# A change to a kernel

A Trainium2 kernel in raw Bass. Each change is traced through the code before it is run; then its result is given, and at the end why.

## The kernel

This version passes the check below.

~~~python
from contextlib import ExitStack
import concourse.bass as bass
from concourse import mybir
ALU = mybir.AluOpType
ACT = mybir.ActivationFunctionType
AX = mybir.AxisListType
F32 = mybir.dt.float32
F16 = mybir.dt.float16
ds = bass.ds
P = 128
EPS = 1e-5
TOPK = 2
def build(nc, x, Wq, bq, Wk, bk, Wv, bv, Wpos, Wf, bf, u, v, gamma, beta, W13, W2, Wr, peT, ident, sel, tri, out):
    B, S, D = x.shape
    H, HD = u.shape
    E, F, _ = W2.shape
    T = S // P
    GH = 4
    NG = H // GH
    N = B * NG
    U = GH * T
    FT = -(-F // P)
    FW = [min(P, F - P * f) for f in range(FT)]
    NU = B * E // N
    SCALE = 1.0 / float(D) ** 0.5
    SLOT = P // GH
    assert D == P and S == T * P and SLOT == 4 * HD and NU == 2 and E == 8 and NG == 4
    HIDDEN_AT = {0: (0, 0), 2: (0, 1), 5: (0, 2), 7: (1, 0), 10: (1, 1), 12: (1, 2)}
    DOWN_AT = {8: [(0, 0), (0, 1)], 9: [(0, 2), (0, 3)], 14: [(1, 0), (1, 1)], 15: [(1, 2), (1, 3)]}
    with ExitStack() as ctx:
        def sb(name, shape, dt=F32):
            return ctx.enter_context(nc.sbuf_tensor(name, shape, dt))
        def sem(name):
            return ctx.enter_context(nc.semaphore(name))
        scratch = nc.dram_tensor("scratch", [GH, S * (S + 1)], F32).ap()
        acc = sb("acc", [P, B, T, D])
        xnT = sb("xnT", [P, 2, B, S], F16)
        quT = sb("quT", [P, 2, B, S], F16)
        qvT = sb("qvT", [P, 2, B, S], F16)
        kT = sb("kT", [P, 2, B, S], F16)
        heads = sb("heads", [P, N, U * HD])
        vv = heads[:, :, :].bitcast(F16).rearrange("p n (c g k d) -> p n c g k d", c=T, g=GH, k=2)
        w13 = sb("w13", [P, 2, E, 2 * F], F16)
        w2 = sb("w2", [P, 2, E, FT, D], F16)
        pall = sb("pall", [P, NG, S], F16)
        idf = sb("idf", [P, P])
        selb = sb("selb", [P, 2, 2, NG, P], F16)
        cw = sb("cw", [P, B * T, E])
        wf_sb = sb("wf_sb", [P, D])
        sums = sb("sums", [P, 2, U])
        rs = sb("rs", [P, U])
        nmax = sb("nmax", [P, U])
        bdr = sb("bdr", [P, GH, T, S])
        bdw = sb("bdw", [P, 2, T, S + 1])
        qus = sb("qus", [P, S], F16)
        qvs = sb("qvs", [P, S], F16)
        ks = sb("ks", [P, S], F16)
        ps = sb("ps", [P, S], F16)
        PTh = sb("PTh", [P, 2, S], F16)
        PTl = sb("PTl", [P, 2, S], F16)
        tmp = sb("tmp", [P, U, HD])
        hb = sb("hb", [P, 2, S])
        hh = sb("hh", [P, FT, S], F16)
        hl = sb("hl", [P, FT, S], F16)
        bank = [ctx.enter_context(nc.psum_tensor(f"bank{i}", [P, 512], F32)) for i in range(8)]
        ac_ps, y_ps, bd_ps, tp_ps, x1_ps, x3_ps, misc = bank[0], bank[1], bank[2], bank[3:5], bank[5], bank[6], bank[7]
        bdr_f = bdr[:, :, :, :].rearrange("p a t s -> p (a t s)")
        xn1 = bdr_f[:, 0:2 * S].rearrange("p (r t d) -> p r t d", r=2, t=T)
        xn2 = bdr_f[:, 2 * S:4 * S].rearrange("p (r t d) -> p r t d", r=2, t=T)
        x2T = bdr_f[:, 4 * S:6 * S].rearrange("p (r s) -> p r s", r=2)
        bdw_f = bdw[:, :, :, :].rearrange("p a t s -> p (a t s)")
        wstage = bdw_f[:, 0:2 * 2 * F].rearrange("p (r f) -> p r f", r=2)
        w2stage = bdw_f[:, 4 * F:4 * F + 2 * FT * D].rearrange("p (r f d) -> p r f d", r=2, f=FT)
        Sb_f = bdr_f[:, 6 * S:8 * S]
        wq_sb, wk_sb, wv_sb, wp_sb = (Sb_f[:, i * D:(i + 1) * D] for i in range(4))
        pe_sb = Sb_f[:, 4 * D:4 * D + S]
        Pb_f = bdr_f[:, 8 * S:10 * S]
        rows = Pb_f[0:7, 0:D]
        bv_bc = Pb_f[:, D:2 * D]
        bf_bc = Pb_f[:, 2 * D:3 * D]
        cols = Pb_f[:, 3 * D:3 * D + 8]
        wr_f = Pb_f[:, 3 * D + 8:3 * D + 8 + E]
        mv1 = Pb_f[:, 3 * D + 32:3 * D + 32 + 2 * T].rearrange("p (t k) -> p t k", k=2)
        mv2 = Pb_f[:, 3 * D + 48:3 * D + 48 + 2 * T].rearrange("p (t k) -> p t k", k=2)
        st6 = Pb_f[:, 3 * D + 64:3 * D + 64 + 6 * T].rearrange("p (t k) -> p t k", k=6)
        sd1 = Pb_f[:, 3 * D + 96:3 * D + 96 + T]
        sd2 = Pb_f[:, 3 * D + 104:3 * D + 104 + T]
        rd1 = Pb_f[:, 3 * D + 112:3 * D + 112 + T]
        rd2 = Pb_f[:, 3 * D + 120:3 * D + 120 + T]
        tri_sb = Pb_f[:, 4 * D:4 * D + E * E].rearrange("p (e j) -> p e j", j=E)
        BT = B * T
        lg = Pb_f[:, 5 * D:5 * D + BT * E].rearrange("p (i e) -> p i e", e=E)
        wr_h = qus[:, 0:E]
        wr_l = qus[:, E:2 * E]
        pT_h, pT_l = qvs[:, :], ks[:, :]
        mx = hb[:, 0, 0:BT]
        den = hb[:, 0, 64:64 + BT]
        rden = hb[:, 0, 128:128 + BT]
        rank = hb[:, 1, 0:BT * E].rearrange("p (i e) -> p i e", e=E)
        cmp1 = bdr_f[:, 0:BT * E * E].rearrange("p (i e j) -> p i e j", e=E, j=E)
        cmp2 = bdw_f[:, 0:BT * E * E].rearrange("p (i e j) -> p i e j", e=E, j=E)
        aT = bdr[:, 0, 0:2, :]
        def j_ring(su, f):
            return (FT * su + f) % 2
        def v_part(b, c, k):
            return vv[:, ds(b * NG, NG), c, :, k, :] if not isinstance(b, int) else vv[:, b * NG:(b + 1) * NG, c, :, k, :]
        def v_rows(c):
            return hb[:, 0, c * D:(c + 1) * D].rearrange("p (n g d) -> p n g d", n=NG, g=GH)
        RA = 3
        LT, LL, LV = 2, 3, 4
        names = """v_hi v_lo thi ot ou c_in w_in0 w_in1 x_in w13_hi w13_lo w2_hi w2_lo
            rowsT cols_c cols_s wr_hi wr_lo p_mm p_hi p_lo p_rep p_all mask
            st ag ve sd rd nrm1 st2 ag2 ve2 sd2 rd2 nrm2 accd x1T xhi xlo x2Tm x2Tc qkv qu_hi qv_hi k_hi qu_lo qv_lo k_lo v_c lgm lgc
            route ex selq cwd
            zc qrep krep vrep qus_r ks_r qvs_r ps_r
            ac bd bdev ttr ex_d t te pv rsd oev x13 thd a_d h_d hhi hlo y accs
            met gath fT fTc fy fo""".split()
        s = {n: sem(n) for n in names}
        s_bdw = [sem("bd_written0"), sem("bd_written1")]
        s_bdr = [sem(f"bd_read{g}") for g in range(GH)]
        s_out = sem("out_written")
        s_w = [s["w_in0"], s["w_in1"]]
        NCONST = 17
        block = ctx.enter_context(nc.Block())
        def ge(eng, name, value):
            if isinstance(value, int) and value < 1:
                return
            eng.wait_ge(s[name] if isinstance(name, str) else name, value)
        def met(eng):
            eng.sem_inc(s["met"], 1)
        def hi_lo_terms(n):
            return [(0, 0), (0, 1), (1, 0), (1, 1)][:n]
        @block.sync
        def _(sp):
            sp.dma_start(acc[:, :, :, :].rearrange("p b t d -> p b (t d)"),
                         x.rearrange("b (p t) d -> p b (t d)", t=T)).then_inc(s["x_in"], 16)
            for r, a in enumerate((bq, bk, u, v, gamma, beta)):
                a1 = a.rearrange("h d -> (h d)") if len(a.shape) == 2 else a
                sp.dma_start(rows[r:r + 1, :], a1.rearrange("(a d) -> a d", a=1)).then_inc(s["c_in"], 16)
            sp.dma_start(rows[6:7, :], bq.rearrange("(a d) -> a d", a=1)).then_inc(s["c_in"], 16)
            for dst, a in ((wq_sb, Wq), (wk_sb, Wk), (wv_sb, Wv), (wp_sb, Wpos), (wf_sb[:, :], Wf), (wr_f, Wr),
                           (pe_sb, peT), (idf[:, :], ident), (selb[:, :, :, :, :], sel)):
                sp.dma_start(dst, a).then_inc(s["c_in"], 16)
            sp.dma_start(bv_bc, bv.partition_broadcast(P)).then_inc(s["c_in"], 16)
            sp.dma_start(bf_bc, bf.partition_broadcast(P)).then_inc(s["c_in"], 16)
            sp.dma_start(tri_sb.rearrange("p e j -> p (e j)"), tri.partition_broadcast(P)).then_inc(s["mask"], 16)
            for e in range(E):
                r = e % 2
                ge(sp, "w2_lo", e - 1)
                sp.dma_start(wstage[:, r, :], W13[e]).then_inc(s_w[r], 16)
                sp.dma_start(w2stage[:, r, 0:FT - 1, :],
                             W2[e, 0:(FT - 1) * P, :].rearrange("(f p) d -> p f d", p=P)).then_inc(s_w[r], 16)
                sp.dma_start(w2stage[0:FW[-1], r, FT - 1, :], W2[e, (FT - 1) * P:F, :]).then_inc(s_w[r], 16)
            def write_scores(n, g):
                ge(sp, "bdev", U * n + T * (g + 1))
                met(sp)
                if not isinstance(n, int) or n > 0:
                    ge(sp, s_bdr[g], 16 * n)
                    met(sp)
                sp.dma_start(scratch[g].rearrange("(p w) -> p w", p=P),
                             bdw[:, g % 2, :, :].rearrange("p t s -> p (t s)")).then_inc(s_bdw[g % 2], 16)
            def read_scores(n, g):
                ge(sp, s_bdw[g % 2], 16 * (2 * n + g // 2 + 1))
                met(sp)
                ge(sp, "t", U * (n - 1) + T * (g + 1))
                met(sp)
                sp.dma_start(bdr[:, g, :, :].rearrange("p t s -> p (t s)"),
                             scratch[g, S:S * (S + 1)].rearrange("(p w) -> p w", p=P)).then_inc(s_bdr[g], 16)
            ge(sp, "w2_lo", E)
            for g in range(GH):
                write_scores(0, g)
            ge(sp, "cwd", 1)
            for g in range(RA):
                read_scores(0, g)
            def body(n, last):
                for g in range(GH):
                    if g + RA < GH:
                        read_scores(n, g + RA)
                    elif not last:
                        read_scores(n + 1, g + RA - GH)
                    if not last:
                        write_scores(n + 1, g)
            body(0, False)
            with sp.Fori(1, N - 1) as n:
                body(n, False)
            body(N - 1, True)
            with sp.Fori(0, B) as b:
                sp.wait_ge(s["fo"], b + 1)
                met(sp)
                sp.dma_start(out[ds(b, 1)].rearrange("a (p t) d -> p (a t d)", t=T),
                             acc[:, ds(b, 1), :, :].rearrange("p a t d -> p (a t d)")).then_inc(s_out, 16)
            sp.wait_ge(s_out, 16 * B)
        @block.gpsimd
        def _(pool):
            for e in range(E):
                r = e % 2
                pool.wait_ge(s_w[r], 48 * (e // 2 + 1))
                pool.tensor_copy(w13[:, 0, e, :], wstage[:, r, :]).then_inc(s["w13_hi"], 1)
                pool.tensor_copy(w2[:, 0, e, 0:FT - 1, :], w2stage[:, r, 0:FT - 1, :]).then_inc(s["w2_hi"], 1)
                pool.tensor_copy(w2[0:FW[-1], 0, e, FT - 1, :], w2stage[0:FW[-1], r, FT - 1, :]).then_inc(s["w2_hi"], 1)
                pool.wait_ge(s["w13_hi"], e + 1)
                pool.tensor_tensor(w13[:, 1, e, :], wstage[:, r, :], w13[:, 0, e, :], ALU.subtract).then_inc(s["w13_lo"], 1)
                pool.wait_ge(s["w2_hi"], 2 * e + 2)
                pool.tensor_tensor(w2[:, 1, e, 0:FT - 1, :], w2stage[:, r, 0:FT - 1, :], w2[:, 0, e, 0:FT - 1, :],
                                   ALU.subtract)
                pool.wait_ge(s["w13_lo"], e + 1)
                pool.tensor_tensor(w2[0:FW[-1], 1, e, FT - 1, :], w2stage[0:FW[-1], r, FT - 1, :],
                                   w2[0:FW[-1], 0, e, FT - 1, :], ALU.subtract).then_inc(s["w2_lo"], 1)
            for b in range(B):
                pool.wait_ge(s["nrm1"], b + 1)
                pool.tensor_tensor(acc[:, b, :, :], acc[:, b, :, :],
                                   bf_bc.unsqueeze(1).broadcast_to([P, T, D]), ALU.add).then_inc(s["accd"], 1)
            pool.wait_ge(s["cwd"], 1)
            pool.memset(bdw[:, :, :, 0:1], 0.0).then_inc(s["zc"], 1)
            def copy_p(n):
                ge(pool, "p_all", NG)
                if not isinstance(n, int) or n > 0:
                    ge(pool, "bd", U * n)
                met(pool)
                pool.tensor_copy(ps[:, :], pall[:, ds(n % NG, 1), :].rearrange("p a s -> p (a s)")).then_inc(s["ps_r"], 1)
            def split_hidden(n, su, f):
                j = NU * FT * n + FT * su + f
                w = FW[f]
                ge(pool, "h_d", j + 1)
                ge(pool, "y", T * (NU * n + su))
                met(pool)
                pool.tensor_copy(hh[0:w, f, :], hb[0:w, j_ring(su, f), :]).then_inc(s["hhi"], 1)
                ge(pool, "hhi", j + 1)
                pool.tensor_tensor(hl[0:w, f, :], hb[0:w, j_ring(su, f), :], hh[0:w, f, :], ALU.subtract).then_inc(s["hlo"], 1)
            def body(n, last):
                for i in range(U):
                    if i in HIDDEN_AT:
                        split_hidden(n, *HIDDEN_AT[i])
                if not last:
                    copy_p(n + 2)
            copy_p(0)
            copy_p(1)
            body(0, False)
            with pool.Fori(1, N - 2) as n:
                body(n, False)
            body(N - 2, True)
            body(N - 1, True)
            def gather_heads(b, r):
                pool.wait_ge(s["oev"], N)
                ge(pool, "fT", b - r)
                met(pool)
                dst = (Pb_f if r else Sb_f)[:, 0:T * D].rearrange("p (t n m) -> p n t m", t=T, n=NG)
                for n in range(NG):
                    src = heads[:, ds(b * NG + n, 1), :].rearrange("p a m -> p (a m)")
                    ins = pool.tensor_copy(dst[:, n].rearrange("p t (g d) -> p t g d", d=HD),
                                           src.rearrange("p (g t d) -> p t g d", g=GH, t=T))
                ins.then_inc(s["gath"], 1)
            gather_heads(0, 0)
            gather_heads(1, 1)
            with pool.Fori(1, B // 2) as i:
                for r in range(2):
                    gather_heads(2 * i + r, r)
        @block.scalar
        def _(act):
            act.wait_ge(s["rowsT"], 1)
            act.activation(cols[:, 0:6], misc[:, 0:6], ACT.Copy).then_inc(s["cols_c"], 1)
            act.wait_ge(s["p_mm"], 1)
            act.activation(pT_h, bank[2][:, :], ACT.Copy).then_inc(s["p_hi"], 1)
            for g in range(NG):
                act.wait_ge(s["p_rep"], g + 1)
                act.activation(pall[:, g, :], bank[3 + g % 2][:, :], ACT.Copy).then_inc(s["p_all"], 1)
            act.wait_ge(s["cols_s"], 2)
            def batch(b, r):
                act.wait_ge(s["ve"], b + 1)
                act.activation(sd1, sd1, ACT.Sqrt).then_inc(s["sd"], 1)
                act.wait_ge(s["ve2"], b + 1)
                act.activation(sd2, sd2, ACT.Sqrt).then_inc(s["sd2"], 1)
                act.wait_ge(s["x1T"], b + 1)
                act.activation(xnT[:, 0, ds(b, 1), :].rearrange("p a s -> p (a s)"), bank[0][:, :],
                               ACT.Copy).then_inc(s["xhi"], 1)
                act.wait_ge(s["x2Tm"], b + 1)
                act.activation(x2T[:, r, :].rearrange("p (q t) -> p q t", t=T),
                               bank[1][:, :].rearrange("p (t q) -> p q t", t=T),
                               ACT.Identity, bias=cols[:, 5:6], scale=cols[:, 4:5]).then_inc(s["x2Tc"], 1)
                act.wait_ge(s["qkv"], 3 * b + 1)
                act.activation(quT[:, 0, ds(b, 1), :].rearrange("p a s -> p (a s)"), bank[3][:, :], ACT.Identity,
                               bias=cols[:, 6:7]).then_inc(s["qu_hi"], 1)
                act.activation(qvT[:, 0, ds(b, 1), :].rearrange("p a s -> p (a s)"), bank[3][:, :], ACT.Identity,
                               bias=cols[:, 7:8]).then_inc(s["qv_hi"], 1)
                act.wait_ge(s["qkv"], 3 * b + 2)
                act.activation(kT[:, 0, ds(b, 1), :].rearrange("p a s -> p (a s)"), bank[4][:, :], ACT.Identity,
                               bias=cols[:, 1:2]).then_inc(s["k_hi"], 1)
                for c in range(T):
                    act.wait_ge(s["v_c"], b + 1)
                    ins = act.activation(v_part(b, c, 0), v_rows(c), ACT.Copy)
                ins.then_inc(s["v_hi"], 1)
            batch(0, 0)
            batch(1, 1)
            with act.Fori(1, B // 2) as i:
                for r in range(2):
                    batch(2 * i + r, r)
            act.wait_ge(s["route"], 1)
            act.activation(lg, lg, ACT.Exp).then_inc(s["ex"], 1)
            def evac_qv(n):
                ge(act, "qrep", n + 1)
                act.activation(qvs[:, :].rearrange("p (t q) -> p t q", t=T),
                               bd_ps[:, :].rearrange("p (q t) -> p t q", t=T), ACT.Copy).then_inc(s["qvs_r"], 1)
            def evac_k(n):
                ge(act, "krep", n + 1)
                act.activation(ks[:, :], x3_ps[:, :], ACT.Copy).then_inc(s["ks_r"], 1)
            def evac_scores(n, i):
                g, t = divmod(i, T)
                if t == 0:
                    ge(act, s_bdw[g % 2], 16 * (2 * n + g // 2))
                ge(act, "bd", U * n + i + 1)
                act.activation(bdw[:, g % 2, t, 1:S + 1], bd_ps[:, :], ACT.Copy).then_inc(s["bdev"], 1)
            def softmax_exp(n, i):
                k = U * n + i
                ge(act, "ttr", k + 1)
                e = bdr[:, i // T, i % T, :]
                act.activation(e, e, ACT.Exp, bias=nmax[:, i:i + 1], scale=-1.0,
                               accum_out=sums[:, ds(n % 2, 1), i:i + 1].rearrange("p a b -> p (a b)")).then_inc(s["ex_d"], 1)
            def evac_hi(n, i):
                k = U * n + i
                ge(act, "t", k + 1)
                ge(act, "pv", k - 1)
                act.activation(PTh[:, i % 2, :], tp_ps[i % 2][:, :], ACT.Copy).then_inc(s["thi"], 1)
            def gate(n, su, f):
                j = NU * FT * n + FT * su + f
                w = FW[f]
                ge(act, "x13", j + 1)
                ge(act, "hlo", j - 1)
                act.activation(hb[0:w, j_ring(su, f), :], x1_ps[0:w, :], ACT.Tanh, scale=0.5).then_inc(s["thd"], 1)
            def body(n, first, last):
                for i in range(U):
                    if not last:
                        evac_scores(n + 1, i)
                    if i - 1 in HIDDEN_AT:
                        gate(n, *HIDDEN_AT[i - 1])
                    softmax_exp(n, i)
                    if i >= LT:
                        evac_hi(n, i - LT)
                    elif not first:
                        evac_hi(n - 1, U + i - LT)
                if not last:
                    evac_k(n + 1)
            act.wait_ge(s["zc"], 1)
            evac_qv(0)
            for i in range(U):
                evac_scores(0, i)
            evac_k(0)
            evac_qv(1)
            body(0, True, False)
            with act.Fori(1, N - 1) as n:
                evac_qv(n + 1)
                body(n, False, False)
            body(N - 1, False, True)
            for i in range(U - LT, U):
                evac_hi(N - 1, i)
            def evac_heads(b, r):
                ge(act, "fT", b + 1)
                ge(act, "fy", b - r)
                act.activation(aT[:, r, :], bank[0][:, :], ACT.Copy).then_inc(s["fTc"], 1)
            evac_heads(0, 0)
            evac_heads(1, 1)
            with act.Fori(1, B // 2) as i:
                for r in range(2):
                    evac_heads(2 * i + r, r)
        @block.tensor
        def _(pe):
            pe.wait_ge(s["c_in"], 16 * 18)
            pe.transpose(misc[:, 0:7], rows, idf[0:7, 0:7]).then_inc(s["rowsT"], 1)
            pe.matmul(bank[2][:, :], wp_sb, pe_sb, start=True, stop=True).then_inc(s["p_mm"], 1)
            pe.wait_ge(s["p_hi"], 1)
            pe.wait_ge(s["p_lo"], 1)
            for g in range(NG):
                ge(pe, "p_all", g - 1)
                for part, src in enumerate((pT_h, pT_l)):
                    mm = pe.matmul(bank[3 + g % 2][:, :], selb[:, 1, part, g, :], src, start=(part == 0), stop=(part == 1))
                mm.then_inc(s["p_rep"], 1)
            pe.wait_ge(s["p_all"], NG)
            pe.wait_ge(s["wr_lo"], 1)
            def batch(b, r):
                pe.wait_ge(s["nrm1"], b + 1)
                ge(pe, "xlo", b)
                for t in range(T):
                    mm = pe.transpose(bank[0][:, t * P:(t + 1) * P], xn1[:, r, t, :],
                                      idf[:, :])
                mm.then_inc(s["x1T"], 1)
                pe.wait_ge(s["nrm2"], b + 1)
                ge(pe, "x2Tc", b)
                for t in range(T):
                    mm = pe.transpose(bank[1][:, t * P:(t + 1) * P], xn2[:, r, t, :],
                                      idf[:, :])
                mm.then_inc(s["x2Tm"], 1)
                pe.wait_ge(s["x2Tc"], b + 1)
                xt = x2T[:, r, :]
                ge(pe, "qv_lo", b)
                pe.matmul(bank[3][:, :], wq_sb, xt, start=True, stop=True).then_inc(s["qkv"], 1)
                ge(pe, "k_lo", b)
                pe.matmul(bank[4][:, :], wk_sb, xt, start=True, stop=True).then_inc(s["qkv"], 1)
                ge(pe, "v_c", b)
                for c in range(T):
                    mm = pe.matmul(bank[5][:, c * D:(c + 1) * D],
                                   x2T[:, r, c * P:(c + 1) * P], wv_sb, start=True, stop=True)
                mm.then_inc(s["qkv"], 1)
                pe.wait_ge(s["xlo"], b + 1)
                terms = hi_lo_terms(4)
                for t in range(T):
                    for m, (a, w) in enumerate(terms):
                        mm = pe.matmul(misc[:, ds((b * T + t) * E, E)],
                                       xnT[:, a, ds(b, 1), t * P:(t + 1) * P].rearrange("p a s -> p (a s)"),
                                       wr_l if w else wr_h, start=(m == 0), stop=(m == 3))
                mm.then_inc(s["lgm"], 1)
            batch(0, 0)
            batch(1, 1)
            with pe.Fori(1, B // 2) as i:
                for r in range(2):
                    batch(2 * i + r, r)
            pe.wait_ge(s["lgc"], 1)
            pe.wait_ge(s["v_lo"], B)
            pe.wait_ge(s["k_lo"], B)
            pe.wait_ge(s["qv_lo"], B)
            pe.wait_ge(s["w2_lo"], E)
            def replicate(dst, src, pattern, n):
                for part in range(2):
                    mm = pe.matmul(dst[:, :], selb[:, pattern, part, ds(n % NG, 1), :].rearrange("p a m -> p (a m)"),
                                   src[:, part, ds(n // NG, 1), :].rearrange("p a s -> p (a s)"),
                                   start=(part == 0), stop=(part == 1))
                return mm
            def rep_qv(n):
                if not isinstance(n, int) or n > 0:
                    ge(pe, "bdev", U * n)
                replicate(bd_ps, qvT, 0, n).then_inc(s["qrep"], 1)
            def rep_qu_k(n):
                if not isinstance(n, int) or n > 0:
                    ge(pe, "h_d", NU * FT * n)
                replicate(x1_ps, quT, 0, n).then_inc(s["vrep"], 1)
                replicate(x3_ps, kT, 1, n).then_inc(s["krep"], 1)
            def position_scores(n, i):
                g, t = divmod(i, T)
                if i == 0:
                    ge(pe, "qvs_r", n + 1)
                    ge(pe, "ps_r", n + 1)
                ge(pe, "bdev", U * n + i)
                r = slice(SLOT * g, SLOT * (g + 1))
                pe.matmul(bd_ps[:, :], qvs[r, t * P:(t + 1) * P], ps[r, :], start=True, stop=True).then_inc(s["bd"], 1)
            def content_scores(n, i):
                g, t = divmod(i, T)
                if i == 0:
                    ge(pe, "qus_r", n + 1)
                    ge(pe, "ks_r", n + 1)
                ge(pe, "ttr", U * n + i)
                r = slice(SLOT * g, SLOT * (g + 1))
                pe.matmul(ac_ps[:, :], qus[r, t * P:(t + 1) * P], ks[r, :], start=True, stop=True).then_inc(s["ac"], 1)
            def transposes(n, i):
                k = U * n + i
                ge(pe, "ex_d", k + 1)
                ge(pe, "te", k - 1)
                for c in range(T):
                    mm = pe.transpose(tp_ps[i % 2][:, c * P:(c + 1) * P], bdr[:, i // T, i % T, c * P:(c + 1) * P], idf[:, :])
                mm.then_inc(s["t"], 1)
            def weighted_v(n, i):
                g, t = divmod(i, T)
                k = U * n + i
                ge(pe, "te", k + 1)
                if i == 0:
                    ge(pe, "oev", n)
                steps = [(c, pt) for c in range(T) for pt in (PTh, PTl)]
                for m, (c, pt) in enumerate(steps):
                    mm = pe.matmul(misc[:, i * 2 * HD:(i + 1) * 2 * HD], pt[:, i % 2, c * P:(c + 1) * P],
                                   vv[:, ds(n, 1), c, g, :, :].rearrange("p a k d -> p (a k d)"),
                                   start=(m == 0), stop=(m == len(steps) - 1))
                mm.then_inc(s["pv"], 1)
            def hidden(n, su, f):
                j = NU * FT * n + FT * su + f
                w = FW[f]
                ge(pe, "h_d", j)
                e, b = n // NG, NU * (n % NG) + su
                for dst, o in ((x1_ps, 0), (x3_ps, F)):
                    for m, (wp, xp) in enumerate(hi_lo_terms(3)):
                        mm = pe.matmul(dst[0:w, :],
                                       w13[:, wp, ds(e, 1), o + P * f:o + P * f + w].rearrange("p a m -> p (a m)"),
                                       xnT[:, xp, ds(b, 1), :].rearrange("p a s -> p (a s)"),
                                       start=(m == 0), stop=(m == 2))
                mm.then_inc(s["x13"], 1)
            def down(n, su, t):
                y = T * (NU * n + su) + t
                e = n // NG
                if t == 0:
                    ge(pe, "hlo", FT * (NU * n + su) + FT)
                    ge(pe, "accs", T * (NU * n + su))
                o = t * D
                steps = [(f, hp, wp) for f in range(FT) for hp, wp in hi_lo_terms(3)]
                for m, (f, hp, wp) in enumerate(steps):
                    w = FW[f]
                    h = (hl if hp else hh)[0:w, f, t * P:(t + 1) * P]
                    mm = pe.matmul(y_ps[:, o:o + D], h, w2[0:w, wp, ds(e, 1), f, :].rearrange("p a d -> p (a d)"),
                                   start=(m == 0), stop=(m == len(steps) - 1))
                mm.then_inc(s["y"], 1)
            def body(n, first, last):
                for i in range(U):
                    content_scores(n, i)
                    if not last:
                        position_scores(n + 1, i)
                    if i >= LV:
                        weighted_v(n, i - LV)
                    elif not first:
                        weighted_v(n - 1, U + i - LV)
                    if i >= LT:
                        transposes(n, i - LT)
                    elif not first:
                        transposes(n - 1, U + i - LT)
                    if i in HIDDEN_AT:
                        hidden(n, *HIDDEN_AT[i])
                    for su, t in DOWN_AT.get(i, []):
                        down(n, su, t)
                if not last:
                    rep_qu_k(n + 1)
            rep_qv(0)
            for i in range(U):
                position_scores(0, i)
            rep_qu_k(0)
            rep_qv(1)
            body(0, True, False)
            with pe.Fori(1, N - 1) as n:
                rep_qv(n + 1)
                body(n, False, False)
            body(N - 1, False, True)
            for i in range(U, U + LV):
                weighted_v(N - 1, i - LV)
                if i - LT < U:
                    transposes(N - 1, i - LT)
            pe.wait_ge(s["oev"], N)
            pe.wait_ge(s["accs"], N * NU * T)
            def project(b, r):
                pe.wait_ge(s["gath"], b + 1)
                ge(pe, "fTc", b)
                for t in range(T):
                    mm = pe.transpose(bank[0][:, t * P:(t + 1) * P], Sb_f[:, t * D:(t + 1) * D] if r == 0 else
                                      Pb_f[:, t * D:(t + 1) * D], idf[:, :])
                mm.then_inc(s["fT"], 1)
                pe.wait_ge(s["fTc"], b + 1)
                ge(pe, "fo", b)
                for t in range(T):
                    mm = pe.matmul(bank[2][:, t * D:(t + 1) * D], aT[:, r, t * P:(t + 1) * P], wf_sb[:, :],
                                   start=True, stop=True)
                mm.then_inc(s["fy"], 1)
            project(0, 0)
            project(1, 1)
            with pe.Fori(1, B // 2) as i:
                for r in range(2):
                    project(2 * i + r, r)
        @block.vector
        def _(dve):
            V = nc.vector
            dve.wait_ge(s["cols_c"], 1)
            V.tensor_tensor(cols[:, 6:7], cols[:, 0:1], cols[:, 2:3], ALU.add).then_inc(s["cols_s"], 1)
            V.tensor_tensor(cols[:, 7:8], cols[:, 0:1], cols[:, 3:4], ALU.add).then_inc(s["cols_s"], 1)
            V.tensor_copy(wr_h, wr_f).then_inc(s["wr_hi"], 1)
            dve.wait_ge(s["wr_hi"], 1)
            V.tensor_tensor(wr_l, wr_f, wr_h, ALU.subtract).then_inc(s["wr_lo"], 1)
            dve.wait_ge(s["p_hi"], 1)
            V.tensor_tensor(pT_l, bank[2][:, :], pT_h, ALU.subtract).then_inc(s["p_lo"], 1)
            dve.wait_ge(s["cols_s"], 2)
            dve.wait_ge(s["x_in"], 16)
            def norm_rows(b, src, dst, mv, sd, rd, s_st, s_ag, s_ve, s_sd, s_rd, s_nrm):
                ge(dve, s_ag, T * b)
                for t in range(T):
                    V.bn_stats(st6[:, t, :], src(t)).then_inc(s[s_st], 1)
                for t in range(T):
                    dve.wait_ge(s[s_st], T * b + t + 1)
                    met(dve)
                    V.bn_aggr(mv[:, t, :], st6[:, t, :]).then_inc(s[s_ag], 1)
                dve.wait_ge(s[s_ag], T * (b + 1))
                V.tensor_scalar(sd, mv[:, :, 1], EPS, None, ALU.add).then_inc(s[s_ve], 1)
                dve.wait_ge(s[s_sd], b + 1)
                V.reciprocal(rd, sd).then_inc(s[s_rd], 1)
                dve.wait_ge(s[s_rd], b + 1)
                for t in range(T):
                    ins = V.tensor_scalar(dst(t), src(t), mv[:, t, 0:1], rd[:, t:t + 1], ALU.subtract, ALU.mult)
                ins.then_inc(s[s_nrm], 1)
            def batch(b, ring):
                def tile_of(a, r):
                    return lambda t: a[:, r, t, :] if isinstance(r, int) else \
                        a[:, ds(r, 1), t, :].rearrange("p a d -> p (a d)")
                norm_rows(b, tile_of(acc, b), tile_of(xn1, ring), mv1, sd1, rd1, "st", "ag", "ve", "sd", "rd", "nrm1")
                dve.wait_ge(s["nrm1"], b + 1)
                norm_rows(b, tile_of(xn1, ring), tile_of(xn2, ring), mv2, sd2, rd2, "st2", "ag2", "ve2", "sd2", "rd2",
                          "nrm2")
                def low(name, dst, src, hi, bias, after, count):
                    dve.wait_ge(s[after], count)
                    one = lambda a: a[:, ds(b, 1), :].rearrange("p a s -> p (a s)")
                    if bias is None:
                        V.tensor_tensor(one(dst), src, one(hi), ALU.subtract).then_inc(s[name], 1)
                    else:
                        V.scalar_tensor_tensor(out=one(dst), in0=src, scalar=bias, in1=one(hi), op0=ALU.add,
                                               op1=ALU.subtract).then_inc(s[name], 1)
                low("xlo", xnT[:, 1], bank[0][:, :], xnT[:, 0], None, "xhi", b + 1)
                low("qu_lo", quT[:, 1], bank[3][:, :], quT[:, 0], cols[:, 6:7], "qv_hi", b + 1)
                low("qv_lo", qvT[:, 1], bank[3][:, :], qvT[:, 0], cols[:, 7:8], "qv_hi", b + 1)
                low("k_lo", kT[:, 1], bank[4][:, :], kT[:, 0], cols[:, 1:2], "k_hi", b + 1)
                dve.wait_ge(s["qkv"], 3 * b + 3)
                ge(dve, "v_lo", b)
                V.tensor_tensor(hb[:, 0, :].rearrange("p (c d) -> p c d", c=T),
                                bank[5][:, :].rearrange("p (c d) -> p c d", c=T),
                                bv_bc.unsqueeze(1).broadcast_to([P, T, D]), ALU.add).then_inc(s["v_c"], 1)
                dve.wait_ge(s["v_hi"], b + 1)
                for c in range(T):
                    ins = V.tensor_tensor(v_part(b, c, 1), v_rows(c), v_part(b, c, 0), ALU.subtract)
                ins.then_inc(s["v_lo"], 1)
            batch(0, 0)
            batch(1, 1)
            with dve.Fori(1, B // 2) as i:
                for r in range(2):
                    batch(2 * i + r, r)
            chain = [0]
            def step(ins):
                ins.then_inc(s["selq"], 1)
                chain[0] += 1
                dve.wait_ge(s["selq"], chain[0])
            dve.wait_ge(s["lgm"], B)
            dve.wait_ge(s["mask"], 16)
            V.tensor_copy(lg, misc[:, 0:BT * E].rearrange("p (i e) -> p i e", e=E)).then_inc(s["lgc"], 1)
            dve.wait_ge(s["lgc"], 1)
            step(V.tensor_reduce(mx, lg, AX.X, ALU.max))
            V.tensor_tensor(lg, lg, mx.unsqueeze(2).broadcast_to([P, BT, E]), ALU.subtract).then_inc(s["route"], 1)
            dve.wait_ge(s["ex"], 1)
            dve.wait_ge(s["w2_lo"], E)
            pj = lg.unsqueeze(2).broadcast_to([P, BT, E, E])
            pi = lg.unsqueeze(3).broadcast_to([P, BT, E, E])
            step(V.tensor_tensor(cmp1, pj, pi, ALU.is_gt))
            step(V.tensor_tensor(cmp2, pj, pi, ALU.is_equal))
            step(V.tensor_tensor(cmp2, cmp2, tri_sb.unsqueeze(1).broadcast_to([P, BT, E, E]), ALU.mult))
            step(V.tensor_tensor(cmp1, cmp1, cmp2, ALU.add))
            step(V.tensor_reduce(rank, cmp1, AX.X, ALU.add))
            step(V.tensor_scalar(rank, rank, float(TOPK), 0.5, ALU.is_lt, ALU.mult))
            step(V.tensor_tensor(rank, rank, lg, ALU.mult))
            step(V.tensor_reduce(den, rank, AX.X, ALU.add))
            step(V.tensor_scalar(den, den, 2.0, None, ALU.mult))
            step(V.reciprocal(rden, den))
            V.tensor_tensor(cw[:, :, :], rank, rden.unsqueeze(2).broadcast_to([P, BT, E]), ALU.mult).then_inc(s["cwd"], 1)
            dve.wait_ge(s["accd"], B)
            dve.wait_ge(s["cwd"], 1)
            def evac_qu(n):
                ge(dve, "vrep", n + 1)
                V.tensor_copy(qus[:, :].rearrange("p (t q) -> p t q", t=T),
                              x1_ps[:, :].rearrange("p (q t) -> p t q", t=T)).then_inc(s["qus_r"], 1)
            def add_scores(n, i):
                g, t = divmod(i, T)
                k = U * n + i
                ge(dve, "ac", k + 1)
                if t == 0:
                    ge(dve, s_bdr[g], 16 * (n + 1))
                ge(dve, "ex_d", k - U + 1) if not isinstance(n, int) or n > 0 else None
                met(dve)
                V.tensor_tensor_reduce(out=bdr[:, g, t, :], in0=ac_ps[:, :], in1=bdr[:, g, t, :],
                                       scale=-SCALE, scalar=3.0e38, op0=ALU.add, op1=ALU.min,
                                       accum_out=nmax[:, i:i + 1]).then_inc(s["ttr"], 1)
            def evac_T(n, i):
                k = U * n + i
                ge(dve, "thi", k + 1)
                ge(dve, "pv", k - 1)
                V.tensor_tensor(PTl[:, i % 2, :], tp_ps[i % 2][:, :], PTh[:, i % 2, :], ALU.subtract).then_inc(s["te"], 1)
            def evac_out(n):
                ge(dve, "pv", U * (n + 1))
                V.reciprocal(rs[:, :], sums[:, ds(n % 2, 1), :].rearrange("p a i -> p (a i)")).then_inc(s["rsd"], 1)
                ge(dve, "rsd", n + 1)
                o = misc[:, 0:U * 2 * HD].rearrange("p (i k d) -> p i k d", k=2, d=HD)
                w = rs[:, :].unsqueeze(2).broadcast_to([P, U, HD])
                out_n = heads[:, ds(n, 1), :].rearrange("p a m -> p (a m)").rearrange("p (i d) -> p i d", d=HD)
                V.tensor_copy(tmp[:, :, :], o[:, :, 1, :]).then_inc(s["ot"], 1)
                ge(dve, "ot", n + 1)
                V.tensor_tensor(tmp[:, :, :], o[:, :, 0, :], tmp[:, :, :], ALU.add).then_inc(s["ou"], 1)
                ge(dve, "ou", n + 1)
                V.tensor_tensor(out_n, tmp[:, :, :], w, ALU.mult).then_inc(s["oev"], 1)
            def hidden(n, su, f):
                j = NU * FT * n + FT * su + f
                w = FW[f]
                ge(dve, "thd", j + 1)
                h = hb[0:w, j_ring(su, f), :]
                V.scalar_tensor_tensor(out=h, in0=h, scalar=1.0, in1=x1_ps[0:w, :], op0=ALU.add,
                                       op1=ALU.mult).then_inc(s["a_d"], 1)
                ge(dve, "a_d", j + 1)
                V.tensor_tensor(h, h, x3_ps[0:w, :], ALU.mult).then_inc(s["h_d"], 1)
            def add_expert(n, su, t):
                y = T * (NU * n + su) + t
                e, b = n // NG, NU * (n % NG) + su
                ge(dve, "y", T * (NU * n + su + 1))
                ge(dve, "accs", y)
                a = acc[:, ds(b, 1), t, :].rearrange("p a d -> p (a d)")
                V.scalar_tensor_tensor(out=a, in0=y_ps[:, t * D:(t + 1) * D],
                                       scalar=cw[:, ds(b * T + t, 1), ds(e, 1)].rearrange("p a e -> p (a e)"),
                                       in1=a, op0=ALU.mult, op1=ALU.add).then_inc(s["accs"], 1)
            def body(n, first, last):
                for i in range(U + 1):
                    if i < U:
                        if i == LV and not first:
                            evac_out(n - 1)
                        add_scores(n, i)
                        if i >= LL:
                            evac_T(n, i - LL)
                        elif not first:
                            evac_T(n - 1, U + i - LL)
                    if i - 1 in HIDDEN_AT:
                        hidden(n, *HIDDEN_AT[i - 1])
                    for su, t in DOWN_AT.get(i - 1, []):
                        if t == T - 1:
                            for tt in range(T):
                                add_expert(n, su, tt)
                if not last:
                    evac_qu(n + 1)
            evac_qu(0)
            body(0, True, False)
            with dve.Fori(1, N - 1) as n:
                body(n, False, False)
            body(N - 1, False, True)
            for i in range(U - LL, U):
                evac_T(N - 1, i)
            evac_out(N - 1)
            with dve.Fori(0, B) as b:
                dve.wait_ge(s["fy"], b + 1)
                a = acc[:, ds(b, 1), :, :].rearrange("p a t d -> p (a t d)")
                V.tensor_tensor(a, a, bank[2][:, :], ALU.add).then_inc(s["fo"], 1)
_INS = ['L0_attn_x', 'L0_attn_Wq', 'L0_attn_bq', 'L0_attn_Wk', 'L0_attn_bk', 'L0_attn_Wv', 'L0_attn_bv',
        'L0_attn_Wpos', 'L0_attn_Wf', 'L0_attn_bf', 'L0_attn_u', 'L0_attn_v', 'L0_attn_gamma', 'L0_attn_beta',
        'L0_ffn_W13', 'L0_ffn_W2', 'L0_ffn_Wr']
def shape_constants(S, D, H, HD, E):
    import numpy as np
    pos = np.arange(S, dtype=np.float32)
    inv_freq = (np.float32(1.0) / np.power(np.float32(10000.0), np.arange(0.0, D, 2.0, dtype=np.float32) / np.float32(D)))
    angles = pos[:, None] * inv_freq[None, :].astype(np.float32)
    pe = np.zeros((S, D), np.float32)
    pe[:, 0::2] = np.sin(angles)
    pe[:, 1::2] = np.cos(angles)
    sel = np.zeros((H, HD, 2, 2, H // 4, 4, 4, HD), np.float16)
    for h in range(H):
        for d in range(HD):
            for pattern, parts in enumerate(((0, 0, 1, 1), (0, 1, 0, 1))):
                for copy, part in enumerate(parts):
                    sel[h, d, pattern, part, h // 4, h % 4, copy, d] = 1.0
    tri = np.tril(np.ones((E, E), np.float32), -1)
    return {
        "peT": np.ascontiguousarray(pe.T), "ident": np.eye(128, dtype=np.float32),
        "sel": sel.reshape(H * HD, 2, 2, H // 4, 128), "tri": tri.reshape(-1),
    }
def kernel(**inputs):
    import numpy as _np
    import concourse.bacc as _bacc
    from concourse import mybir as _mybir
    from concourse.bass_utils import run_bass_kernel_spmd as _run
    nc = _bacc.Bacc("TRN2", target_bir_lowering=False, num_devices=1)
    arrays, args = {}, []
    given = {n: _np.ascontiguousarray(inputs[n]) for n in _INS}
    B, S, D = given['L0_attn_x'].shape
    H, HD = given['L0_attn_u'].shape
    E = given['L0_ffn_Wr'].shape[1]
    given.update(shape_constants(S, D, H, HD, E))
    for name, a in given.items():
        arrays[f"in_{name}_dram"] = a
        args.append(nc.dram_tensor(f"in_{name}_dram", a.shape, _mybir.dt.from_np(a.dtype), kind="ExternalInput").ap())
    args.append(nc.dram_tensor("out_0_dram", (B, S, D), F32, kind="ExternalOutput").ap())
    build(nc, *args)
    r = _run(nc, [arrays], core_ids=[0])
    return r.results[0]["out_0_dram"]
~~~

## The check

Each version is built for the chip and then run in the instruction-level simulator with its race detector on. The run must end, and the outputs must be finite and agree with the reference within bounds. A version can fail by a data race, a semaphore race, a deadlock, NaN or inf, wrong values, a read of memory that it has not written, or a refusal by the build. The simulator fills memory that was never written with NaN and refuses most reads of bytes that still belong to an earlier tile.

## Change 1, to the kernel above

~~~diff
--- before.py
+++ after.py
@@ -25,8 +25,8 @@
     SCALE = 1.0 / float(D) ** 0.5
     SLOT = P // GH
     assert D == P and S == T * P and SLOT == 4 * HD and NU == 2 and E == 8 and NG == 4
-    HIDDEN_AT = {0: (0, 0), 2: (0, 1), 5: (0, 2), 7: (1, 0), 10: (1, 1), 12: (1, 2)}
-    DOWN_AT = {8: [(0, 0), (0, 1)], 9: [(0, 2), (0, 3)], 14: [(1, 0), (1, 1)], 15: [(1, 2), (1, 3)]}
+    HIDDEN_AT = {1: (0, 0), 3: (0, 1), 5: (0, 2), 7: (1, 0), 10: (1, 1), 12: (1, 2)}
+    DOWN_AT = {0: (1, (0, 1)), 1: (1, (2, 3)), 8: (0, (0, 1)), 9: (0, (2, 3))}
     with ExitStack() as ctx:
         def sb(name, shape, dt=F32):
             return ctx.enter_context(nc.sbuf_tensor(name, shape, dt))
@@ -59,6 +59,7 @@
         PTh = sb("PTh", [P, 2, S], F16)
         PTl = sb("PTl", [P, 2, S], F16)
         tmp = sb("tmp", [P, U, HD])
+        ob = sb("ob", [P, U * 2 * HD])
         hb = sb("hb", [P, 2, S])
         hh = sb("hh", [P, FT, S], F16)
         hl = sb("hl", [P, FT, S], F16)
@@ -108,7 +109,7 @@
             return hb[:, 0, c * D:(c + 1) * D].rearrange("p (n g d) -> p n g d", n=NG, g=GH)
         RA = 3
         LT, LL, LV = 2, 3, 4
-        names = """v_hi v_lo thi ot ou c_in w_in0 w_in1 x_in w13_hi w13_lo w2_hi w2_lo
+        names = """v_hi v_lo thi oc ou c_in w_in0 w_in1 x_in w13_hi w13_lo w2_hi w2_lo
             rowsT cols_c cols_s wr_hi wr_lo p_mm p_hi p_lo p_rep p_all mask
             st ag ve sd rd nrm1 st2 ag2 ve2 sd2 rd2 nrm2 accd x1T xhi xlo x2Tm x2Tc qkv qu_hi qv_hi k_hi qu_lo qv_lo k_lo v_c lgm lgc
             route ex selq cwd
@@ -212,12 +213,6 @@
                                    bf_bc.unsqueeze(1).broadcast_to([P, T, D]), ALU.add).then_inc(s["accd"], 1)
             pool.wait_ge(s["cwd"], 1)
             pool.memset(bdw[:, :, :, 0:1], 0.0).then_inc(s["zc"], 1)
-            def copy_p(n):
-                ge(pool, "p_all", NG)
-                if not isinstance(n, int) or n > 0:
-                    ge(pool, "bd", U * n)
-                met(pool)
-                pool.tensor_copy(ps[:, :], pall[:, ds(n % NG, 1), :].rearrange("p a s -> p (a s)")).then_inc(s["ps_r"], 1)
             def split_hidden(n, su, f):
                 j = NU * FT * n + FT * su + f
                 w = FW[f]
@@ -227,19 +222,24 @@
                 pool.tensor_copy(hh[0:w, f, :], hb[0:w, j_ring(su, f), :]).then_inc(s["hhi"], 1)
                 ge(pool, "hhi", j + 1)
                 pool.tensor_tensor(hl[0:w, f, :], hb[0:w, j_ring(su, f), :], hh[0:w, f, :], ALU.subtract).then_inc(s["hlo"], 1)
-            def body(n, last):
+            def norm_heads(n):
+                ge(pool, "oc", n + 1)
+                o = ob[:, :].rearrange("p (i k d) -> p i k d", k=2, d=HD)
+                pool.tensor_tensor(tmp[:, :, :], o[:, :, 0, :], o[:, :, 1, :], ALU.add).then_inc(s["ou"], 1)
+                ge(pool, "ou", n + 1)
+                out_n = heads[:, ds(n, 1), :].rearrange("p a m -> p (a m)").rearrange("p (i d) -> p i d", d=HD)
+                pool.tensor_tensor(out_n, tmp[:, :, :], rs[:, :].unsqueeze(2).broadcast_to([P, U, HD]),
+                                   ALU.mult).then_inc(s["oev"], 1)
+            def body(n, first):
                 for i in range(U):
                     if i in HIDDEN_AT:
                         split_hidden(n, *HIDDEN_AT[i])
-                if not last:
-                    copy_p(n + 2)
-            copy_p(0)
-            copy_p(1)
-            body(0, False)
-            with pool.Fori(1, N - 2) as n:
+                    if i == LV and not first:
+                        norm_heads(n - 1)
+            body(0, True)
+            with pool.Fori(1, N) as n:
                 body(n, False)
-            body(N - 2, True)
-            body(N - 1, True)
+            norm_heads(N - 1)
             def gather_heads(b, r):
                 pool.wait_ge(s["oev"], N)
                 ge(pool, "fT", b - r)
@@ -326,10 +326,14 @@
                 ge(act, "x13", j + 1)
                 ge(act, "hlo", j - 1)
                 act.activation(hb[0:w, j_ring(su, f), :], x1_ps[0:w, :], ACT.Tanh, scale=0.5).then_inc(s["thd"], 1)
-            def body(n, first, last):
+            def body(n, first, last, ahead=True):
                 for i in range(U):
                     if not last:
                         evac_scores(n + 1, i)
+                    if i == U - 1 and not last:
+                        evac_k(n + 1)
+                        if ahead:
+                            evac_qv(n + 2)
                     if i - 1 in HIDDEN_AT:
                         gate(n, *HIDDEN_AT[i - 1])
                     softmax_exp(n, i)
@@ -337,8 +341,6 @@
                         evac_hi(n, i - LT)
                     elif not first:
                         evac_hi(n - 1, U + i - LT)
-                if not last:
-                    evac_k(n + 1)
             act.wait_ge(s["zc"], 1)
             evac_qv(0)
             for i in range(U):
@@ -346,9 +348,9 @@
             evac_k(0)
             evac_qv(1)
             body(0, True, False)
-            with act.Fori(1, N - 1) as n:
-                evac_qv(n + 1)
+            with act.Fori(1, N - 2) as n:
                 body(n, False, False)
+            body(N - 2, False, False, ahead=False)
             body(N - 1, False, True)
             for i in range(U - LT, U):
                 evac_hi(N - 1, i)
@@ -460,7 +462,7 @@
                 k = U * n + i
                 ge(pe, "te", k + 1)
                 if i == 0:
-                    ge(pe, "oev", n)
+                    ge(pe, "oc", n)
                 steps = [(c, pt) for c in range(T) for pt in (PTh, PTl)]
                 for m, (c, pt) in enumerate(steps):
                     mm = pe.matmul(misc[:, i * 2 * HD:(i + 1) * 2 * HD], pt[:, i % 2, c * P:(c + 1) * P],
@@ -493,11 +495,15 @@
                     mm = pe.matmul(y_ps[:, o:o + D], h, w2[0:w, wp, ds(e, 1), f, :].rearrange("p a d -> p (a d)"),
                                    start=(m == 0), stop=(m == len(steps) - 1))
                 mm.then_inc(s["y"], 1)
-            def body(n, first, last):
+            def body(n, first, last, ahead=True):
                 for i in range(U):
                     content_scores(n, i)
                     if not last:
                         position_scores(n + 1, i)
+                    if i == U - 1 and not last:
+                        rep_qu_k(n + 1)
+                        if ahead:
+                            rep_qv(n + 2)
                     if i >= LV:
                         weighted_v(n, i - LV)
                     elif not first:
@@ -508,24 +514,26 @@
                         transposes(n - 1, U + i - LT)
                     if i in HIDDEN_AT:
                         hidden(n, *HIDDEN_AT[i])
-                    for su, t in DOWN_AT.get(i, []):
-                        down(n, su, t)
-                if not last:
-                    rep_qu_k(n + 1)
+                    su, tiles = DOWN_AT.get(i, (0, ()))
+                    for t in tiles:
+                        if not (su and first):
+                            down(n - su, su, t)
             rep_qv(0)
             for i in range(U):
                 position_scores(0, i)
             rep_qu_k(0)
             rep_qv(1)
             body(0, True, False)
-            with pe.Fori(1, N - 1) as n:
-                rep_qv(n + 1)
+            with pe.Fori(1, N - 2) as n:
                 body(n, False, False)
+            body(N - 2, False, False, ahead=False)
             body(N - 1, False, True)
             for i in range(U, U + LV):
                 weighted_v(N - 1, i - LV)
                 if i - LT < U:
                     transposes(N - 1, i - LT)
+            for t in range(T):
+                down(N - 1, 1, t)
             pe.wait_ge(s["oev"], N)
             pe.wait_ge(s["accs"], N * NU * T)
             def project(b, r):
@@ -659,16 +667,14 @@
                 V.tensor_tensor(PTl[:, i % 2, :], tp_ps[i % 2][:, :], PTh[:, i % 2, :], ALU.subtract).then_inc(s["te"], 1)
             def evac_out(n):
                 ge(dve, "pv", U * (n + 1))
-                V.reciprocal(rs[:, :], sums[:, ds(n % 2, 1), :].rearrange("p a i -> p (a i)")).then_inc(s["rsd"], 1)
-                ge(dve, "rsd", n + 1)
-                o = misc[:, 0:U * 2 * HD].rearrange("p (i k d) -> p i k d", k=2, d=HD)
-                w = rs[:, :].unsqueeze(2).broadcast_to([P, U, HD])
-                out_n = heads[:, ds(n, 1), :].rearrange("p a m -> p (a m)").rearrange("p (i d) -> p i d", d=HD)
-                V.tensor_copy(tmp[:, :, :], o[:, :, 1, :]).then_inc(s["ot"], 1)
-                ge(dve, "ot", n + 1)
-                V.tensor_tensor(tmp[:, :, :], o[:, :, 0, :], tmp[:, :, :], ALU.add).then_inc(s["ou"], 1)
-                ge(dve, "ou", n + 1)
-                V.tensor_tensor(out_n, tmp[:, :, :], w, ALU.mult).then_inc(s["oev"], 1)
+                ge(dve, "oev", n)
+                V.tensor_copy(ob[:, :], misc[:, 0:U * 2 * HD])
+                V.reciprocal(rs[:, :], sums[:, ds(n % 2, 1), :].rearrange("p a i -> p (a i)")).then_inc(s["oc"], 1)
+            def copy_p(n):
+                ge(dve, "p_all", NG)
+                if not isinstance(n, int) or n > 0:
+                    ge(dve, "bd", U * n)
+                V.tensor_copy(ps[:, :], pall[:, ds(n % NG, 1), :].rearrange("p a s -> p (a s)")).then_inc(s["ps_r"], 1)
             def hidden(n, su, f):
                 j = NU * FT * n + FT * su + f
                 w = FW[f]
@@ -682,37 +688,46 @@
                 y = T * (NU * n + su) + t
                 e, b = n // NG, NU * (n % NG) + su
                 ge(dve, "y", T * (NU * n + su + 1))
-                ge(dve, "accs", y)
+                ge(dve, "accs", T * (NU * n + su))
                 a = acc[:, ds(b, 1), t, :].rearrange("p a d -> p (a d)")
                 V.scalar_tensor_tensor(out=a, in0=y_ps[:, t * D:(t + 1) * D],
                                        scalar=cw[:, ds(b * T + t, 1), ds(e, 1)].rearrange("p a e -> p (a e)"),
                                        in1=a, op0=ALU.mult, op1=ALU.add).then_inc(s["accs"], 1)
-            def body(n, first, last):
+            def add_experts(n, i, first):
+                su, tiles = DOWN_AT.get(i, (0, ()))
+                if T - 1 in tiles and not (su and first):
+                    for t in range(T):
+                        add_expert(n - su, su, t)
+            def body(n, first, last, ahead=True):
                 for i in range(U + 1):
                     if i < U:
                         if i == LV and not first:
                             evac_out(n - 1)
                         add_scores(n, i)
+                        if i == U - 1 and not last:
+                            evac_qu(n + 1)
+                            if ahead:
+                                copy_p(n + 2)
                         if i >= LL:
                             evac_T(n, i - LL)
                         elif not first:
                             evac_T(n - 1, U + i - LL)
                     if i - 1 in HIDDEN_AT:
                         hidden(n, *HIDDEN_AT[i - 1])
-                    for su, t in DOWN_AT.get(i - 1, []):
-                        if t == T - 1:
-                            for tt in range(T):
-                                add_expert(n, su, tt)
-                if not last:
-                    evac_qu(n + 1)
+                    add_experts(n, i - 1, first)
+            copy_p(0)
             evac_qu(0)
+            copy_p(1)
             body(0, True, False)
-            with dve.Fori(1, N - 1) as n:
+            with dve.Fori(1, N - 2) as n:
                 body(n, False, False)
+            body(N - 2, False, False, ahead=False)
             body(N - 1, False, True)
             for i in range(U - LL, U):
                 evac_T(N - 1, i)
             evac_out(N - 1)
+            for t in range(T):
+                add_expert(N - 1, 1, t)
             with dve.Fori(0, B) as b:
                 dve.wait_ge(s["fy"], b + 1)
                 a = acc[:, ds(b, 1), :, :].rearrange("p a t d -> p (a t d)")
~~~

### Trace

1. The diff in order.
 - `HIDDEN_AT` and `DOWN_AT`: second-unit downs of head group n-1 move to i = 0, 1 of body n.
 - New SBUF tile `ob`, [P, 256] fp32. Semaphore `ot` becomes `oc`.
 - gpsimd: `copy_p` leaves and `norm_heads` arrives (`ob`, `tmp`, `rs`, `heads`; `oc`, `ou`, `oev`). The loop runs 1 to N-1.
 - scalar: `evac_k(n+1)` and `evac_qv(n+2)` move into i = 15 (`ks`, `qvs`, banks 6 and 2).
 - tensor: `weighted_v` waits `oc`; `rep_qu_k(n+1)` and `rep_qv(n+2)` move into i = 15; downs use the new table plus a tail.
 - vector: `evac_out` shrinks to a copy and a reciprocal; `copy_p` arrives; the `accs` wait loosens; `evac_qu` moves to i = 15; `add_experts` and a tail arrive.

2. Space. SLOT = 32 gives HD = 8, so `ob` takes 1024 bytes per partition. B and F are not printed. `lg` must fit in 1024 words from offset 640, so B*T is at most 48. Trying B = 8 and F = 341, in bytes: `acc`, the four transposed tensors and `heads` 98304; `w13` 21824; `w2` 12288; `pall` 4096; `idf` 512; `selb` 4096; `cw` 1024; `wf_sb` 512; `sums`, `rs`, `nmax` 256; `bdr` 32768; `bdw` 16416; the four 1 KiB operands 4096; `PTh` and `PTl` 4096; `tmp` 512; `hb` 4096; `hh` and `hl` 6144. That is 211040, and 212064 with `ob`, against about 212,800. It fits by about 700 bytes for those guessed shapes; the printed lines do not fix them.

3. Is `ob` complete when gpsimd reads it? `V.tensor_copy(ob[:, :], misc[...])` carries no increment; `reciprocal(...).then_inc(s["oc"], 1)` follows on the same queue. The Trainium skill's VectorE page says that the next op does not start until the pipe has drained, but warns that this drain is no visibility fence without a semaphore. Here the consumer waits on the later instruction's completion semaphore, and ScalarE/VectorE queues are strict FIFO, so the increment follows the copy. The reciprocal does not read `ob`. `ob`, `tmp`, `rs` and `heads` are all in SBUF, so gpsimd may touch them.

4. Is `ob` or `rs` overwritten while gpsimd still reads? `evac_out(n)` waits `oev` >= n, meaning `norm_heads(0..n-1)` are finished. At n = 0 the wait is skipped and nothing was read; at n = N-1 it asks N-1. `tmp` is written by `norm_heads(n)` only after `oc` n+1, itself behind `oev` n; the multiply waits `ou` n+1. Closed.

5. `misc` and `heads`. `weighted_v(n, 0)` waits `oc` >= n, hence group n-1's copy out of bank 7 is done before a new write. `heads[n]` aliases the V parts of group n; `norm_heads(n)` writes it after `oc` n+1, which follows `pv` >= 16(n+1), the last matmul to read them. `sums[n%2]` is rewritten by the exps of n+2, which need a `ttr` issued after `evac_out(n)` on VectorE.

6. Could gpsimd and VectorE block each other? Body n: gpsimd splits f = 0 and 1, then `norm_heads(n-1)` waits `oc` n. VectorE reaches `evac_out(n-1)` at i = 4, needing `pv` 16n (PE at i = 3) and `oev` n-1 (gpsimd's body n-1). The f = 1 split needs VectorE's hidden at i = 4, after `evac_out`. The gate for (0,2) waits `hlo` >= 6n+1, only the first split. No cycle.

7. Hidden and down order. `split_hidden(n,0,0)` waits `y` >= 8n: the downs of (n-1,1) at PE i = 0 and 1. PE issues `hidden(n,0,0)` at i = 1 before tiles 2 and 3, but that waits only `h_d` 6n, and the downs wait `hlo` 6n, all from body n-1. `split_hidden(n,1,0)` waits `y` 8n+4, the downs at i = 8, 9, whose `hlo` 6n+3 comes from the hidden at i = 5. The gate at (1,1), j = 6n+4, waits `hlo` >= 6n+3, so the ring slot is free.

8. `y_ps` and `acc`. Down (n,0) waits `accs` 8n, produced by `add_experts(n, 1)` at VectorE i = 2; PE asks at i = 8. Each add waits for all four tiles of `y`, so bank 1 is not written during reads. With `accs` >= T*(NU*n+su) the four adds of one group are mutually unordered, yet touch distinct t; the same `acc` tile returns four groups later. Body 0 skips su = 1, and both tails do (N-1, 1), so `accs` ends at N*NU*T.

9. Does `evac_k(n+1)`, now ahead of `softmax_exp(n,15)`, overwrite `ks` under a matmul? It waits `krep` n+2, issued on PE after `content_scores(n,15)`. The Trainium skill's TensorE page states that matmuls start and complete in program order, so that read is over. The same argument covers `qvs` through `qrep` n+3. `evac_qu(n+1)` follows `add_scores(n,15)`, which waits `ac` 16n+16.

10. Banks at i = 15. `rep_qu_k(n+1)` waits `h_d` 6(n+1), met at VectorE i = 13. `rep_qv(n+2)` waits `bdev` 16(n+2), which ScalarE's first act at i = 15 supplies. `hidden(n+1,0,0)` reuses banks 5 and 6 only after `content_scores(n+1,0)` waited `qus_r` and `ks_r`; `position_scores(n+2,0)` waits `qvs_r`.

11. Deadlock at i = 15. PE passes `content_scores(n,15)` with `ttr` from i = 14, then `position_scores(n+1,15)` with `bdev` from i = 14. VectorE's `copy_p(n+2)` needs `bd` 16(n+2), that same position matmul. Its delayed `evac_T(n,12)` is needed only by PE at i = 16, while `weighted_v(n,11)` uses VectorE's i = 14 work. At the start `copy_p(0)` precedes `evac_qu(0)`, which needs `vrep` 1 behind all sixteen position matmuls; `copy_p(1)` waits `bd` 16. These unwind.

12. Counts. `rep_qv`, `evac_qv` and `copy_p` run for 0, 1, then n+2 for n = 0 to N-3: N each. `rep_qu_k`, `evac_k` and `evac_qu` run for 0 and n+1 up to N-1. `norm_heads` runs N times, so `gather_heads` gets `oev` N. The final `acc` add on VectorE waits `fy`, behind PE's wait on all `accs`.

13. No fault stands. The riskiest new access is gpsimd's read of `ob`, closed by the reciprocal's `oc` increment and the `oev` wait; the space margin is the chief uncertainty. The forecast is a pass.

Verdict before the run: it passes the check (chance of passing: 83 in 100).

### Result

The version passed the check.

## Why change 1 passed

A near version deadlocked:

~~~text
DeadlockException: Deadlock detected!
simulate(): machine quiescent with 23 timeline(s) still parked — deadlock:
  Core 0: PE waits for DVE, DVE waits for PE.
  The program has branches, so an instruction said to be still to come may never run.
  Core 0: PE is stuck at I-4068 (Matmult, kernel.p
~~~

From that version to this one:

~~~diff
--- before.py
+++ after.py
@@ -724,10 +724,9 @@
             body(N - 2, False, False, ahead=False)
             body(N - 1, False, True)
-            ge(dve, "y", T * NU * N)
-            for t in range(T):
-                add_expert(N - 1, 1, t)
             for i in range(U - LL, U):
                 evac_T(N - 1, i)
             evac_out(N - 1)
+            for t in range(T):
+                add_expert(N - 1, 1, t)
             with dve.Fori(0, B) as b:
                 dve.wait_ge(s["fy"], b + 1)
~~~

The most fragile place is the pair of tails after `body(N - 1, False, True)`. PE's tail runs `weighted_v(N - 1, 12)` to `weighted_v(N - 1, 15)`, then `down(N - 1, 1, t)`. `weighted_v` waits `ge(pe, "te", k + 1)`. VectorE's body ends at `evac_T(N - 1, 12)`, so `te` stands at 16(N-1)+13 and the tail loop must supply the last three.

The version that passed issues `evac_T(N - 1, 13..15)` and `evac_out(N - 1)` before `add_expert(N - 1, 1, t)`. `te` therefore rises, PE finishes its weighted sums, issues the four downs, and `y` goes from 8N-4 to 8N, which `add_expert` awaits.

The near version placed `ge(dve, "y", T * NU * N)` and the adds first. VectorE waited for `y` = 8N, while PE, likely at `weighted_v(N - 1, 13)`, waited for `te` = 16(N-1)+14, an increment queued behind VectorE's own wait. "PE waits for DVE, DVE waits for PE" and the stuck Matmult I-4068 fit this; the message names neither the semaphores nor the call.

The deciding rule comes from the code together with the Trainium skill's PSUM page: the VectorE queue is strict FIFO, so a wait must not stand ahead of the instruction that its satisfier needs. The older kernel had no PE downs after the tail sums.

On a chip. No chip run of this version is shown, and a pass in the simulator leaves that open.

The trace in hindsight. The forecast was right, but the trace did not test the place where the near version broke. Steps 6, 7 and 11 unwind the loop and start-up waits; steps 8 and 12 mention the tails only for counts and for the final add. None compares the order of VectorE's `evac_T` tail and its adds with PE's `weighted_v` and `down` tail.

No step's conclusion is found false. One detail of step 4 is: `evac_out(0)` is called with a loop value, so `ge` does not skip the `oev` wait; it issues a wait for 0, which is met at once. Step 2's space sum rests on guessed B and F; the pass shows that the actual shapes fit, not those bytes. The result also settles, for the simulator, the doubt over `ob` in steps 3 and 4.

To carry over. When work is deferred past the end of a software-pipelined loop, line up the tails of the engines and check that no wait for the deferred result is queued ahead of an instruction its producer still needs.
